# A change to a kernel

A Trainium2 kernel in raw Bass. Each change is traced through the code before it is run; then its result is given, and at the end why.

## The kernel

This version passes the check below. Parts that the changes do not touch are left out, as marked.

~~~python
from contextlib import ExitStack
import concourse.bass as bass
from concourse import mybir
ALU = mybir.AluOpType
ACT = mybir.ActivationFunctionType
F32 = mybir.dt.float32
F16 = mybir.dt.float16
I32 = mybir.dt.int32
U32 = mybir.dt.uint32
AX = mybir.AxisListType
RMAX = bass.bass_isa.ReduceOp.max
P = 128
TOP = 14
EXPONENT = 0x7F800000
TINY = 2.0 ** -100
LN_SCALE = 2.0 ** 10
# ... lines 17 to 22 stand in the diff
        self.eng, self.sem, self.per, self.n = eng, sem, per, 0
        self.base = call * per + start
    def step(self, instruction):
        instruction.then_inc(self.sem, 1)
        self.n += 1
        assert self.n <= self.per
    def wait(self):
        self.eng.wait_ge(self.sem, self.base + self.n)
    def link(self, instruction):
        self.step(instruction)
        self.wait()
# ... lines 34 to 39 left out
def cutter(arena):
    off = [0]
    def take(shape, dtype, at=None):
        n = 1
        for s in shape:
            n *= s
        words = n * (2 if dtype == F16 else 4) // 4
        a = off[0] if at is None else at
        if at is None:
            off[0] += words
        assert a + words <= arena.shape[1], (a + words, arena.shape)
        v = arena[:, a:a + words]
        if dtype != F32:
            v = v.bitcast(dtype)
        names = "abcdef"[:len(shape)]
        if len(shape) > 1:
            v = v.rearrange(f"p ({' '.join(names)}) -> p {' '.join(names)}",
                            **{names[i]: shape[i] for i in range(1, len(shape))})
        return v
    return take, off
class ExpertWeights:
    CH = 8
    SK = 6
    def __init__(self, nc, st, arena, at, w1, b1, w2):
        def sem(name):
            return st.enter_context(nc.semaphore(name))
        self.w1, self.b1, self.w2 = w1, b1, w2
        self.E, self.D, self.F = E, D, F = w1.shape
        self.KD, self.KF = D // P, F // P
        take, _ = cutter(arena[:, at:])
        self.w1s = take([2, self.KD * F], F16)
        self.w2s = None
        self.raw = take([self.KD * F], F32)
        self.b1n, self.b1T = take([P], F32), take([P], F32)
        self.mw, self.mw4, self.mb = take([1], F32), take([4], F32), take([1], F32)
        self.wp2, self.s1, self.s2, self.inv1, self.inv2, self.hb, self.hp2, self.sh = (
            take([1], F32) for _ in range(8))
        self.en = take([E], F32)
        self.b1_loaded, self.b1_turned, self.en_made, self.init = (
            sem(s) for s in ("b1_loaded", "b1_turned", "en_made", "init3"))
        self.raw_loaded = [sem(f"raw_loaded_{c}") for c in range(4)]
        self.mx_step, self.mx_all, self.s_step, self.s_hi, self.s_lo = (
            sem(s) for s in ("wmx_step", "wmx_all", "s_step", "s_hi", "s_lo"))
        self.pool_passed = sem("pool_passed_w")
    def load(self, sp, e, second):
        D, F, KF = self.D, self.F, self.KF
        for c in range(4):
            if second:
                src = self.w2[bass.ds(e, 1), c * (F // 4):(c + 1) * (F // 4), :]\
                    .rearrange("o (j p) d -> p (o j) d", p=P)
                dst = self.raw.rearrange("p (j d) -> p j d", d=D)[:, c * (KF // 4):(c + 1) * (KF // 4), :]
            else:
                src = self.w1[bass.ds(e, 1), c * P:(c + 1) * P, :].rearrange("o p f -> (o p) f")
                dst = self.raw[:, c * F:(c + 1) * F]
            sp.dma_start(dst, src).then_inc(self.raw_loaded[c], 16)
    def reduce_max(self, pool, u):
        pool.wait_ge(self.mx_step, 5 * (u + 1))
        apart(pool, self.pool_passed)
        pool.partition_all_reduce(self.mw, self.mw, P, RMAX).then_inc(self.mx_all, 1)
    def max_part(self, dve, u, c):
# ... lines 100 to 103 left out
        s.step(dve.tensor_reduce(self.mw4[:, c:c + 1], self.raw[:, c * n:(c + 1) * n], AX.X, ALU.max,
                                 apply_absolute_value=True))
# ... lines 106 to 108 left out
    def scales(self, dve, u, second):
        s = Steps(dve, self.s_step, u, self.SK)
        mw, wp2, hp2, hb = self.mw, self.wp2, self.hp2, self.hb
        dve.wait_ge(self.mx_all, u + 1)
        s.link(dve.tensor_scalar(mw, mw, TINY, None, ALU.max))
        s.link(dve.tensor_scalar(wp2.bitcast(I32), mw.bitcast(I32), EXPONENT, None, ALU.bitwise_and))
        if second:
            s.step(dve.tensor_scalar(self.s2.bitcast(I32), wp2.bitcast(I32), -1, float((254 + TOP) << 23),
                                     ALU.mult, ALU.add))
            s.link(dve.tensor_scalar(self.inv2, wp2, hp2[:, 0:1], 2.0 ** (-2 * TOP), ALU.mult, ALU.mult))
            s.n += 2
            dve.sem_inc(self.s_step, 2)
        else:
            s.step(dve.tensor_scalar(self.s1.bitcast(I32), wp2.bitcast(I32), -1, float((254 + TOP) << 23),
                                     ALU.mult, ALU.add))
            s.link(dve.scalar_tensor_tensor(out=hb, in0=mw, scalar=float(self.D), in1=self.mb, op0=ALU.mult,
                                            op1=ALU.add))
            s.link(dve.tensor_scalar(hp2.bitcast(I32), hb.bitcast(I32), EXPONENT, None, ALU.bitwise_and))
            dve.tensor_scalar(self.inv1, wp2, 2.0 ** -TOP / LN_SCALE, None, ALU.mult)
            s.link(dve.tensor_scalar(self.sh.bitcast(I32), hp2.bitcast(I32), -1, float((254 + TOP) << 23),
                                     ALU.mult, ALU.add))
    def split(self, second):
        return (self.w2s, self.s2) if second else (self.w1s, self.s1)
    def high_part(self, act, u, c, second):
# ... lines 133 to 136 left out
        act.mul(w[:, 0, c * n:(c + 1) * n], self.raw[:, c * n:(c + 1) * n], sc[:, 0:1]).then_inc(self.s_hi, 1)
    def low_part(self, dve, u, c, second):
        n = self.KD * self.F // self.CH
        w, sc = self.split(second)
        dve.wait_ge(self.s_hi, self.CH * u + c + 1)
# ... lines 142 to 148 stand in the diff
    IB = 256
    NB = NI // IB
# ... lines 151 to 168 stand in the diff
    Mb = take([2, IB], F32)
    L = take([2, IB], F32)
# ... lines 171 to 177 stand in the diff
    at = off[0]
    hq = take([KD, IB], F32)
    ch = take([2, 2, D], F16, at)
    feat = take([2, 2, KD, IB], F16)
    e32 = take([KD, IB], F32)
    w1b = take([D], F32)
# ... lines 184 to 187 left out
    ew, ewt = take([NI // P], F32), take([QT], F32)
# ... lines 189 to 199 left out
    hc, wtot, cinv_g, cscale_g = hc_out["hc"], hc_out["wtot"], hc_out["ctx_inv"], hc_out["ctx_scale"]
# ... lines 201 to 206 left out
    with ExitStack() as st:
        def sem(name):
            return st.enter_context(nc.semaphore(name))
        const_loaded, made, tail_zero, tail_loaded, setup = (sem(s) for s in (
# ... lines 211 to 214 left out
        ctx_loaded = [sem(f"ctx_loaded_{g}") for g in range(GROUPS)]
        g_step, g_all, q_all = (sem(s) for s in ("g_step", "g_all", "q_all"))
        c_hi, c_lo, c_kept, ct_done, ct_act, ct_dve = (sem(s) for s in (
            "c_hi", "c_lo", "c_kept", "ct_done", "ct_act", "ct_dve"))
        x_loaded, ln_step, ln_sd, ln_hi, ln_t, et_ready, et_out, q_step, q_hi = (sem(s) for s in (
            "x_loaded", "ln_step", "ln_sd", "ln_hi", "ln_t", "et_ready", "et_out", "q_step", "q_hi"))
        qk_done, scores_ready, max_done, sub_done, exp_done, hi_done, p_ready, slot_free, av_done = (
            sem(s) for s in ("qk_done", "scores_ready", "max_done", "sub_done", "exp_done",
                             "hi_done", "p_ready", "slot_free", "av_done"))
        merge_done, mT_done, dg_step, mb_done, mb_ready, lsum_done, acc_step = (sem(s) for s in (
            "merge_done", "mT_done", "dg_step", "mb_done", "mb_ready", "lsum_done", "acc_step"))
        rows_blank = sem("rows_blank")
        f_hi, f_eh, f_lo, f_out = (sem(s) for s in ("f_hi", "f_eh", "f_lo", "f_out"))
        hc_step, hc_w, e_step = (sem(s) for s in ("hc_step", "hc_w", "e_step"))
        sp_passed, dve_passed = sem("sp_passed"), sem("dve_passed")
        block = st.enter_context(nc.Block())
        LK = 5 * QT + 2
        QK = QT * (KD + 2)
        ACK, HK, EK, DK = KD + 1, 5, 2 * KD, 2 * QT + 2
        @block.sync
        def _(sp):
            def load_x(b):
                sp.dma_start(xs, x[bass.ds(b * IB, IB), :].rearrange("(q p) d -> p q d", p=P))\
                    .then_inc(x_loaded, 16)
# ... lines 239 to 252 left out
            for g in range(GROUPS):
                sp.dma_start(raw[:, g * GT:(g + 1) * GT, :],
                             ctx[g * GT * P:(g + 1) * GT * P, :].rearrange("(j p) d -> p j d", p=P))\
                    .then_inc(ctx_loaded[g], 16)
                if g == 0:
                    with nc.allow_non_contiguous_dma("two columns of w_sim, once"):
                        for n in (1, 2):
                            sp.dma_start(wcol[:, n - 1, :], w_sim[n * D:(n + 1) * D].rearrange("(k p) -> p k", p=P))\
# ... lines 261 to 266 stand in the diff
            sp.dma_start(rows.rearrange("(t p) c -> p t c", p=P), bcast(blank, rows.shape[0] // P))\
                .then_inc(rows_blank, 16)
            for b in range(2):
                sp.wait_ge(ln_step, LK * (b + 1))
                load_x(b + 1)
                store_e(b)
            with sp.Fori(2, NB - 1) as b:
                sp.wait_ge(ln_step, LK * (b + 1))
                load_x(b + 1)
                store_e(b)
# ... lines 277 to 283 stand in the diff
        def _(pool):
            pool.memset(raw[:, JT - 1, :], 0.0).then_inc(tail_zero, 1)
            pool.memset(onesf, 1.0).then_inc(made, 1)
            pool.memset(identf, 0.0).then_inc(made, 1)
            pool.memset(pad, NEVER).then_inc(made, 1)
            pool.memset(zero, 0.0).then_inc(made, 1)
            pool.memset(lneps, LN_EPS / LN_SCALE ** 2).then_inc(made, 1)
            pool.memset(blank, 0.0).then_inc(made, 1)
            pool.wait_ge(made, 6)
            pool.iota(blank[:, D:D + 1].bitcast(U32), pattern=[[0, 1]], base=NI, channel_multiplier=0)\
                .then_inc(made, 1)
            pool.memset(pad[0:JR, :], 0.0).then_inc(made, 1)
            pool.affine_select(out=identf, in_=identf, compare_op=ALU.not_equal, fill=1.0, base=0,
                               pattern=[[-1, P]], channel_multiplier=1).then_inc(made, 1)
            pool.wait_ge(setup, 5)
# ... lines 299 to 304 stand in the diff
                s = Steps(dve, ln_step, b, LK)
                dve.wait_ge(x_loaded, 16 * b + 16)
                for q in range(QT):
                    s.step(dve.bn_stats(stats[:, q, :], xs[:, q, :]))
# ... lines 309 to 377 left out
            def subtract(a):
                dve.tensor_tensor(slot_of(a), slot_of(a), bcast(Mb[:, 0, :], 2), ALU.subtract)\
                   .then_inc(sub_done, 1)
            def low_and_sum(a, first):
                dve.wait_ge(hi_done, a + 1)
                pr = prob[:, bass.ds(a % 3, 1)].rearrange("p o s h i -> p (o s) h i")
                dve.scalar_tensor_tensor(out=pr[:, 1], in0=slot_of(a), scalar=P_SCALE, in1=pr[:, 0],
                                         op0=ALU.mult, op1=ALU.subtract).then_inc(p_ready, 1)
                if first:
                    dve.tensor_copy(L, slot_of(a)).then_inc(slot_free, 1)
                else:
                    dve.wait_ge(slot_free, SLOTS + a)
                    dve.tensor_tensor(L, L, slot_of(a), ALU.add).then_inc(slot_free, 1)
# ... lines 391 to 402 left out
            def take_acc(c):
                s = Steps(dve, acc_step, c, ACK)
                dve.wait_ge(lsum_done, c + 1)
                s.link(dve.reciprocal(R, psL))
                dve.wait_ge(av_done, NP * (c + 1) + 3)
                for k in range(KD):
                    s.step(dve.scalar_tensor_tensor(out=hq[:, k, :], in0=psA[:, k, :], scalar=1 / P_SCALE,
                                                    in1=R, op0=ALU.mult, op1=ALU.mult))
# ... lines 411 to 440 left out
            def pool_update(c):
                s = Steps(dve, hc_step, c, HK)
                s.n = 3
                dve.wait_ge(e_step, EK * (c + 1))
# ... lines 445 to 449 left out
            def iteration(b, first=False, last=False, norms=True):
# ... lines 451 to 469 left out
                for t in range(NP):
# ... lines 471 to 494 left out
                    if norms:
                        if t in (8, 11):
                            query(b + 1, (t - 8) // 3)
                        if t in (10, 12):
# ... lines 499 to 504 stand in the diff
            dve.memset(wtot, 0.0).then_inc(setup, 1)
            dve.wait_ge(made, 9)
            dve.tensor_copy(ident, identf).then_inc(setup, 1)
            dve.wait_ge(const_loaded, 64)
            dve.tensor_reduce(wmx, wcol, AX.X, ALU.max, apply_absolute_value=True).then_inc(setup, 1)
            norm_stats(0)
            s = Steps(dve, setup, 0, 11)
# ... lines 512 to 521 left out
            for g in range(GROUPS):
                dve.wait_ge(ctx_loaded[g], 16)
                dve.tensor_reduce(cmax[:, g * GT:(g + 1) * GT], raw[:, g * GT:(g + 1) * GT, :], AX.X, ALU.max,
                                  apply_absolute_value=True)
# ... lines 526 to 530 left out
            dve.tensor_reduce(cmax[:, JT - 1:JT], raw[:, JT - 1, :], AX.X, ALU.max,
                              apply_absolute_value=True).then_inc(setup, 1)
# ... lines 533 to 553 left out
            running_max(0, NP - 1)
# ... lines 555 to 557 left out
            iteration(1, first=True)
            with dve.Fori(2, NB - 1) as b:
# ... lines 560 to 566 stand in the diff
        @block.scalar
        def _(act):
# ... lines 569 to 580 left out
            def norm_sd(b):
                act.wait_ge(ln_step, LK * b + 2 * QT)
                act.activation(sd, mv[:, :, 1], ACT.Sqrt, bias=lneps[:, 0:1], scale=1 / LN_SCALE ** 2)\
                   .then_inc(ln_sd, 1)
            def norm_hi(b):
                for q in range(QT):
                    act.wait_ge(ln_step, LK * b + 2 * QT + 2 + q)
                    act.copy(eh[:, q, 0, :], xs[:, q, :]).then_inc(ln_hi, 1)
            def norm_turned(b, q, old):
                if old and q == 0:
                    act.wait_ge(et_out, 16 * (b - 1))
                    act.wait_ge(e_step, EK * (b - 1))
                et = eT[:, bass.ds(b % 2, 1)].rearrange("p o s k i -> p (o s k) i")
                act.wait_ge(ln_t, QT * b + q + 1)
                act.copy(et[:, :, q * P:(q + 1) * P], psE).then_inc(et_ready, 1)
            def query_hi(b, q, old):
                if old and q == 0:
                    act.wait_ge(qk_done, NP * b)
                act.wait_ge(q_step, QK * b + (KD + 2) * q + KD + 1)
                act.copy(qT[:, 0, :, q * P:(q + 1) * P], es).then_inc(q_hi, 1)
            def scores(b, t):
                n = b * NP + t
                act.wait_ge(qk_done, n + 1)
# ... lines 604 to 629 left out
            def iteration(b, first=False, last=False, norms=True):
# ... lines 631 to 646 left out
                act.activation(wrow, Mb[:, 1, :], ACT.Exp, bias=neg[:, 0:1], accum_out=ws).then_inc(hc_w, 1)
                for t in range(NP):
# ... lines 649 to 653 left out
                    if norms:
# ... lines 655 to 659 left out
                            norm_turned(b + 1, (t - 6) // 4, True)
                        if t in (9, 12):
# ... lines 662 to 667 stand in the diff
            norm_hi(0)
            for q in range(QT):
# ... lines 670 to 686 left out
            scores(0, NP - 1)
            for q in range(QT):
                query_hi(1, q, True)
            iteration(1, first=True)
            with act.Fori(2, NB - 1) as b:
# ... lines 692 to 697 stand in the diff
        @block.tensor
        def _(pe):
            def turn_e(b, q):
                pe.wait_ge(ln_step, LK * b + 3 * QT + 2 + q)
# ... lines 702 to 706 left out
                mm.then_inc(ln_t, 1)
# ... lines 708 to 716 left out
            def scores(b, t):
# ... lines 718 to 725 left out
                mm.then_inc(qk_done, 1)
# ... lines 727 to 737 left out
            def sums(c):
                pe.wait_ge(slot_free, SLOTS + NP * (c + 1))
# ... lines 740 to 795 left out
            iteration(1, first=True)
            with pe.Fori(2, NB - 1) as b:
                iteration(b)
# ... lines 799 to 836 stand in the diff
    lg, ex, gt = take([QT, E], F32), take([QT, E], F32), take([QT, E], F32)
    lm, lsum, lr = take([QT], F32), take([QT], F32), take([QT], F32)
    m8, ix = take([QT, 8], F32), take([QT, 8], U32)
    ixf = take([2, QT], F32)
    oh = take([2, QT, E], F32)
    mask = take([QT, E], F16)
    count = take([E], F32)
    base, pos, ohp = take([QT, E], F32), take([QT, E], F32), take([2, QT, E], F32)
    pk, kp, dst, away = (take([2, QT], F32) for _ in range(4))
    dsti = [take([2, QT], U32) for _ in range(2)]
    wk, wsum, wi = take([2, QT], F32), take([QT], F32), take([QT], F32)
# ... lines 848 to 854 stand in the diff
    psK = ps[:, 4, 0:2 * QT * E].rearrange("p (n e) -> p n e", e=E)
    psB = ps[:, 4, 0:P]
# ... lines 857 to 866 stand in the diff
            "counted"))
        sent, row_free = [[sem(f"{name}_{v}") for v in range(2)] for name in ("sent", "row_free")]
        sp_passed, dve_passed, pool_passed = (sem(f"{e}_passed_2") for e in ("sp", "dve", "pool"))
        block = st.enter_context(nc.Block())
        YK = 2 * QT + 2 * QT + 1 + 2 * QT
        R1 = 9 + 2 * QT
# ... lines 873 to 884 stand in the diff
                             feats[bass.ds(b, 1)].rearrange("o p f c -> (o p) (f c)")).then_inc(f_loaded[v], 16)
                sp.dma_start(x2[v], x[bass.ds(b * IB, IB), :].rearrange("(q p) d -> p q d", p=P))\
                    .then_inc(x_loaded[v], 16)
            def store(b, v, n):
                sp.wait_ge(y_step, YK * b + 2 * QT)
                apart(sp, sp_passed)
                sp.dma_start(x1_out[bass.ds(b * IB, IB), :].rearrange("(q p) d -> p q d", p=P), x2[v])\
# ... lines 892 to 898 stand in the diff
                for v in range(2):
                    store(2 * n + v, v, n)
# ... lines 901 to 903 left out
                    load(2 * n + v + 2, v)
# ... lines 905 to 907 left out
        def _(pool):
            pool.memset(lneps, LN_EPS / LN_SCALE ** 2).then_inc(made, 1)
            pool.memset(trif, 1.0).then_inc(made, 1)
            pool.iota(tok, pattern=[[P, NI // P]], base=0, channel_multiplier=1).then_inc(made, 1)
            pool.iota(iota8, pattern=[[1, E]], base=0, channel_multiplier=0,
                      allow_small_or_imprecise_dtypes=True).then_inc(made, 1)
            pool.wait_ge(made, 4)
            pool.affine_select(out=trif, in_=trif, compare_op=ALU.is_gt, fill=0.0, base=0,
# ... lines 916 to 923 stand in the diff
            pool.partition_all_reduce(ew.mb, ew.mb, P, RMAX).then_inc(ew.en_made, 1)
            def send(n):
# ... lines 926 to 942 left out
        def _(dve):
# ... lines 944 to 993 left out
            def route_2(c, v, n):
# ... lines 995 to 1013 left out
                s.link(dve.tensor_tensor(wsum, wk[:, 0, :], wk[:, 1, :], ALU.add))
                s.link(dve.tensor_scalar(wsum, wsum, 1e-6, None, ALU.max))
                s.link(dve.reciprocal(wi, wsum))
                s.link(dve.tensor_scalar(wi, wi, tf[:, 0:1], None, ALU.mult))
                info = row[v][:, :, D:D + 4]
                s.step(dve.tensor_copy(info[:, :, 0:1].bitcast(U32).rearrange("p q o -> p (q o)"),
                                       tok[:, bass.ds(c * QT, QT)]))
# ... lines 1021 to 1076 stand in the diff
                if routed:
                    route_1(b - 1)
                y_part(b, v, 1)
# ... lines 1080 to 1090 stand in the diff
                body(2 * n + 1, 1, n)
            dve.wait_ge(ew.en_made, 2)
            for n in range(NB // 2 - LAST, NB // 2):
                for v in range(2):
                    body(2 * n + v, v, n)
                    m = 2 * (n - NB // 2 + LAST) + v
# ... lines 1097 to 1101 left out
                    if m == 1:
                        ew.scales(dve, 0, False)
            route_1(NB - 1)
# ... lines 1105 to 1117 stand in the diff
                    for q in range(QT):
                        act.wait_ge(turned, QT * c + q + 1)
                        act.copy(xT[:, q].rearrange("p s k i -> p (s k) i"), psR[q]).then_inc(xt_ready, 1)
                    act.wait_ge(r_step, RK * c + 3)
                    act.activation(ex, lg, ACT.Exp).then_inc(e_done, 1)
                act.wait_ge(y_step, YK * b + 4 * QT)
                act.activation(sd, mv[:, :, 1], ACT.Sqrt, bias=lneps[:, 0:1], scale=1 / LN_SCALE ** 2)\
                   .then_inc(sd_done, 1)
                act.wait_ge(row_free[v], n + 1)
                for q in range(QT):
                    act.wait_ge(y_step, YK * b + 4 * QT + 2 + q)
                    act.copy(halves[v][:, q, 0:D], xn[:, q, :]).then_inc(hi_done, 1)
# ... lines 1130 to 1135 left out
            act.wait_ge(made, 5)
# ... lines 1137 to 1141 left out
            for n in range(NB // 2 - LAST, NB // 2):
                for v in range(2):
                    body(2 * n + v, v, n)
                    m = 2 * (n - NB // 2 + LAST) + v
                    if m >= 2:
                        for c in (2 * m - 4, 2 * m - 3):
                            ew.high_part(act, 0, c, False)
# ... lines 1149 to 1160 stand in the diff
                if part == 1:
                    mm.then_inc(y_done, 1)
# ... lines 1163 to 1170 left out
            def router(c):
                pe.wait_ge(xt_ready, QT * (c + 1))
                for q in range(QT):
                    for k in range(KD):
                        for s, r in ((0, 0), (0, 1), (1, 0)):
                            mm = pe.matmul(psG[:, q, :], xT[:, q, s, k, :], wrs[:, k, r, :],
                                           start=(k + s + r == 0), stop=(k == KD - 1 and s == 1))
                mm.then_inc(logits, 1)
            def counts(c):
                pe.wait_ge(r_step, RK * c + R1)
                pe.matmul(psK[:, 0:QT, :], tri, mask, start=True, stop=True)
# ... lines 1182 to 1201 stand in the diff
                body(2 * n + 1, 1, n)
            turn_rows(NB - 1, 1)
            router(NB - 1)
            counts(NB - 1)
def experts(nc, ps, arena, cst, ew, b2, rows, out):
    E, D, F, KD, KF, CH, SK = ew.E, ew.D, ew.F, ew.KD, ew.KF, ew.CH, ew.SK
# ... lines 1208 to 1212 left out
    take, _ = cutter(arena[:, :EARLY])
# ... lines 1214 to 1230 left out
    with ExitStack() as st:
        def sem(name):
            return st.enter_context(nc.semaphore(name))
        x_loaded, x_turned, xt_ready, a_step = (sem(s) for s in ("rows_loaded", "x_turned", "xt3_ready", "a_step"))
        h_done, g_done, h_hi, h_lo = (sem(s) for s in ("h_done", "g_done", "h_hi", "h_lo"))
        o_done, o_bias, o_scaled, added, b2_loaded = (sem(s) for s in (
            "o_done", "o_bias", "o_scaled", "added", "b2_loaded"))
        sp_passed = sem("sp_passed_3")
# ... lines 1239 to 1241 left out
        def _(sp):
            def load_rows(e):
                sp.dma_start(Xr, rows[bass.ds(e * CAP, CAP), :].rearrange("(t p) c -> p t c", p=P))\
                    .then_inc(x_loaded, 16)
# ... lines 1246 to 1264 left out
        def _(pool):
            def add_rows(e, more=True):
                for t in range(ST):
                    pool.wait_ge(o_scaled, ST * e + t + 1)
                    apart(pool, ew.pool_passed)
                    pool.indirect_dma_start(
                        out=out, out_offset=bass.IndirectOffsetOnAxis(ap=tk[1][:, t:t + 1], axis=0),
                        in_=oa[t % 2], in_offset=None, bounds_check=NT - 1, oob_is_err=False,
                        compute_op=ALU.add).then_inc(added, 16)
# ... lines 1274 to 1282 left out
        def _(dve):
# ... lines 1284 to 1339 left out
        def _(act):
# ... lines 1341 to 1344 left out
            def layer_1(e):
                for f in range(KF):
# ... lines 1347 to 1355 left out
                    act.mul(hT[:, f, 0, :], h32[f % 2], sh[:, 0:1]).then_inc(h_hi, 1)
                    if 5 <= f < 5 + CH:
                        ew.high_part(act, 2 * e + 1, f - 5, True)
            def layer_2(e, more=True):
                for t in range(ST):
# ... lines 1361 to 1369 left out
                    act.mul(oa[t % 2], o32[t % 2], al[1][:, t:t + 1]).then_inc(o_scaled, 1)
# ... lines 1371 to 1378 left out
        def _(pe):
            def turn(e, t):
                if t >= 2:
                    pe.wait_ge(xt_ready, ST * e + t - 1)
                elif t == 0:
                    pe.wait_ge(x_loaded, 16 * (e + 1))
# ... lines 1385 to 1425 left out
def gated_layer(nc, x, ctx, g_x, g_f, w_sim, b_sim, w_qv, b_qv, w_r, b_r, w1, b1, w2, b2, out):
    x, ctx, out = (a.rearrange("o n d -> (o n) d") for a in (x, ctx, out))
    NI, D = x.shape
    E = w_r.shape[1]
    CAP = max(1, int(1.25 * NI / E))
    ROW = D + 4
    with ExitStack() as st:
        def sbuf(name, shape, dtype):
            return st.enter_context(nc.sbuf_tensor(name, shape, dtype))[:]
        arena = sbuf("arena", [P, 52400], F32)
        cst = {"ident": sbuf("ident", [P, P], F16), "identf": sbuf("identf", [P, P], F32),
               "onesf": sbuf("onesf", [P, P], F32)}
        pooled = sbuf("pooled", [P, 8], F32)
        hc = {"hc": pooled[:, 0:4], "wtot": pooled[:, 4:5], "ctx_inv": pooled[:, 5:6], "ctx_scale": pooled[:, 6:7]}
# ... lines 1440 to 1448 stand in the diff
def kernel(**inputs):
    import numpy as np
# ... lines 1451 to 1462 left out
~~~

## The check

Each version is built for the chip and then run in the instruction-level simulator with its race detector on. The run must end, and the outputs must be finite and agree with the reference within bounds. A version can fail by a data race, a semaphore race, a deadlock, NaN or inf, wrong values, a read of memory that it has not written, or a refusal by the build. The simulator fills memory that was never written with NaN and refuses most reads of bytes that still belong to an earlier tile.

## Change 1, to the kernel above

~~~diff
--- before.py
+++ after.py
@@ -17,6 +17,7 @@
 P_SCALE = 2.0 ** 15
 LN_EPS = 1e-5
 EARLY = 30000
+SMALL = 51700
 NEVER = -1e30
 class Steps:
     def __init__(self, eng, sem, call, per, start=0):
@@ -142,7 +143,118 @@
         dve.scalar_tensor_tensor(out=w[:, 1, c * n:(c + 1) * n], in0=self.raw[:, c * n:(c + 1) * n],
                                  scalar=sc[:, 0:1], in1=w[:, 0, c * n:(c + 1) * n], op0=ALU.mult,
                                  op1=ALU.subtract).then_inc(self.s_lo, 1)
-def attention(nc, ps, arena, cst, x, ctx, w_sim, b_sim, feats, rows, hc_out):
+class MergeOperands:
+    def __init__(self, nc, st, arena, at, NB, w_qv, b_qv, g_x, g_f, w_r, b_r, hc):
+        def sem(name):
+            return st.enter_context(nc.semaphore(name))
+        self.w_qv, self.b_qv, self.g_x, self.g_f, self.w_r, self.b_r, self.hc = w_qv, b_qv, g_x, g_f, w_r, b_r, hc
+        self.D = D = w_qv.shape[1]
+        self.KD = KD = D // P
+        self.FT = FT = 3 * KD
+        E = w_r.shape[1]
+        take, off = cutter(arena)
+        self.W = take([4 * KD, D], F32)
+        self.Wt = take([FT, 2, D], F16)
+        self.ft0 = take([3, 2, KD, 256], F16)
+        self.x20 = take([2, D], F32, off[0] + 2 * 2 * KD * 256 // 2 - 3 * KD * 256)
+        self.end = off[0] + 2 * 2 * KD * 256 // 2 - 3 * KD * 256 + 2 * D
+        take, _ = cutter(arena[:, at:])
+        self.bqb, self.brb = take([D], F32), take([E], F32)
+        self.wr, self.wrs = take([KD, E], F32), take([KD, 2, E], F16)
+        self.mx = take([5], F32)
+        self.u, self.up2, self.sig, self.rp2, self.rsc = (take([1], F32) for _ in range(5))
+        self.sc3 = take([3], F32)
+        self.cY, self.cR, self.tx, self.tf, self.rw = (take([1], F32) for _ in range(5))
+        self.gx, self.gf = take([1], F32), take([1], F32)
+        self.hcn = take([KD], F32)
+        self.t1 = take([2], F32)
+        self.w_loaded = [sem(f"w_loaded_{n}") for n in range(4)]
+        self.p_loaded, self.mx_done, self.mx_router, self.mx_all, self.prep, self.w_hi, self.w_lo, self.t_done = (
+            sem(s) for s in ("p_loaded", "mx_done", "mx_router", "mx_all", "prep", "w_hi", "w_lo", "t_done"))
+        self.f_loaded = [sem("f_loaded_0"), sem("f_loaded_1")]
+        self.x_loaded = [sem("x2_loaded_0"), sem("x2_loaded_1")]
+    def load_small(self, sp):
+        sp.dma_start(self.bqb, self.b_qv.partition_broadcast(P)).then_inc(self.p_loaded, 16)
+        sp.dma_start(self.brb, self.b_r.partition_broadcast(P)).then_inc(self.p_loaded, 16)
+        sp.dma_start(self.gx, self.g_x.partition_broadcast(P)).then_inc(self.p_loaded, 16)
+        sp.dma_start(self.gf, self.g_f.partition_broadcast(P)).then_inc(self.p_loaded, 16)
+        sp.dma_start(self.wr, self.w_r.rearrange("(k p) e -> p k e", p=P)).then_inc(self.p_loaded, 16)
+    def load_weights(self, sp):
+        for n in range(4):
+            part = slice(n * self.KD, (n + 1) * self.KD)
+            sp.dma_start(self.W[:, part, :], self.w_qv.rearrange("(c p) d -> p c d", p=P)[:, part, :])\
+                .then_inc(self.w_loaded[n], 16)
+    def sum_part(self, act, n):
+        act.wait_ge(self.w_loaded[n], 16)
+        size = self.KD * self.D
+        act.activation(self.Wt.rearrange("p c s d -> p (c s d)")[:, 0:size],
+                       self.W.rearrange("p c d -> p (c d)")[:, n * size:(n + 1) * size], ACT.Abs,
+                       accum_out=self.mx[:, n:n + 1]).then_inc(self.mx_done, 1)
+    def max_router(self, dve):
+        dve.wait_ge(self.p_loaded, 80)
+        dve.tensor_reduce(self.mx[:, 4:5], self.wr.rearrange("p k e -> p (k e)"), AX.X, ALU.max,
+                          apply_absolute_value=True).then_inc(self.mx_router, 1)
+    def reduce_max(self, pool):
+        pool.wait_ge(self.mx_router, 1)
+        pool.wait_ge(self.mx_done, 4)
+        pool.partition_all_reduce(self.mx, self.mx, P, RMAX).then_inc(self.mx_all, 1)
+    def scales(self, dve):
+        mx, t1, u, up2, sig, sc3, rp2, rsc, wr, wrs = (
+            self.mx, self.t1, self.u, self.up2, self.sig, self.sc3, self.rp2, self.rsc, self.wr, self.wrs)
+        cinv = self.hc["ctx_inv"]
+        dve.wait_ge(self.mx_all, 1)
+        s = Steps(dve, self.prep, 0, 40)
+        s.link(dve.scalar_tensor_tensor(out=t1[:, 0:1], in0=mx[:, 3:4], scalar=32.0, in1=mx[:, 0:1],
+                                        op0=ALU.mult, op1=ALU.add))
+        s.link(dve.tensor_scalar(t1[:, 0:1], t1[:, 0:1], 1 / LN_SCALE, TINY, ALU.mult, ALU.max))
+        s.link(dve.scalar_tensor_tensor(out=t1[:, 1:2], in0=mx[:, 2:3], scalar=32.0, in1=mx[:, 1:2],
+                                        op0=ALU.mult, op1=ALU.max))
+        s.link(dve.scalar_tensor_tensor(out=u, in0=t1[:, 1:2], scalar=cinv, in1=t1[:, 0:1],
+                                        op0=ALU.mult, op1=ALU.max))
+        s.link(dve.tensor_scalar(up2.bitcast(I32), u.bitcast(I32), EXPONENT, None, ALU.bitwise_and))
+        s.link(dve.tensor_scalar(sig.bitcast(I32), up2.bitcast(I32), -1, float((254 + TOP) << 23),
+                                 ALU.mult, ALU.add))
+        s.step(dve.tensor_scalar(sc3[:, 0:1], sig, 1 / LN_SCALE, None, ALU.mult))
+        s.step(dve.tensor_scalar(sc3[:, 1:2], sig, cinv, None, ALU.mult))
+        s.step(dve.tensor_scalar(sc3[:, 2:3], sig, cinv, 32.0, ALU.mult, ALU.mult))
+        s.link(dve.tensor_scalar(t1[:, 0:1], mx[:, 4:5], TINY, None, ALU.max))
+        s.link(dve.tensor_scalar(rp2.bitcast(I32), t1[:, 0:1].bitcast(I32), EXPONENT, None, ALU.bitwise_and))
+        s.step(dve.tensor_scalar(self.cR, rp2, 2.0 ** -TOP / LN_SCALE, None, ALU.mult))
+        s.link(dve.tensor_scalar(rsc.bitcast(I32), rp2.bitcast(I32), -1, float((254 + TOP) << 23),
+                                 ALU.mult, ALU.add))
+        s.link(dve.tensor_scalar(wrs[:, :, 0, :], wr, rsc[:, 0:1], None, ALU.mult))
+        s.step(dve.scalar_tensor_tensor(out=wrs[:, :, 1, :], in0=wr, scalar=rsc[:, 0:1], in1=wrs[:, :, 0, :],
+                                        op0=ALU.mult, op1=ALU.subtract))
+        self.steps = s.n
+    def fold_hc(self, dve):
+        s = Steps(dve, self.prep, 0, 40)
+        s.n = self.steps
+        s.link(dve.reciprocal(self.rw, self.hc["wtot"]))
+        s.link(dve.tensor_scalar(self.hcn, self.hc["hc"], self.rw[:, 0:1], 1 / LN_SCALE, ALU.mult, ALU.mult))
+        for k in range(self.KD):
+            s.step(dve.scalar_tensor_tensor(out=self.W[:, k, :], in0=self.W[:, 3 * self.KD + k, :],
+                                            scalar=self.hcn[:, k:k + 1], in1=self.W[:, k, :], op0=ALU.mult,
+                                            op1=ALU.add))
+        self.steps = s.n
+    def factors(self, dve):
+        s = Steps(dve, self.prep, 0, 40)
+        s.n = self.steps
+        dve.wait_ge(self.t_done, 2)
+        s.step(dve.tensor_scalar(self.cY, self.up2, self.tx[:, 0:1], 2.0 ** -TOP, ALU.mult, ALU.mult))
+        s.step(dve.tensor_scalar(self.bqb, self.bqb, self.tx[:, 0:1], None, ALU.mult))
+    def gates(self, act):
+        act.wait_ge(self.p_loaded, 80)
+        act.activation(self.tx, self.gx, ACT.Tanh).then_inc(self.t_done, 1)
+        act.activation(self.tf, self.gf, ACT.Tanh).then_inc(self.t_done, 1)
+    def high(self, act, k, ready):
+        act.wait_ge(self.prep, ready)
+        act.mul(self.Wt[:, k, 0, :], self.W[:, k, :], self.sc3[:, k // self.KD:k // self.KD + 1]).then_inc(self.w_hi, 1)
+    def low(self, dve, k):
+        dve.wait_ge(self.w_hi, k + 1)
+        dve.scalar_tensor_tensor(out=self.Wt[:, k, 1, :], in0=self.W[:, k, :],
+                                 scalar=self.sc3[:, k // self.KD:k // self.KD + 1],
+                                 in1=self.Wt[:, k, 0, :], op0=ALU.mult, op1=ALU.subtract).then_inc(self.w_lo, 1)
+def attention(nc, ps, arena, cst, x, ctx, w_sim, b_sim, feats, rows, hc_out, mg):
     D = x.shape[1]
     KD = D // P
     NI, J = x.shape[0], ctx.shape[0]
@@ -151,18 +263,21 @@
     QT = IB // P
     JT = -(-J // P)
     NP = JT // 2
+    FT = mg.FT
     JR = J - (JT - 1) * P
     AHEAD = 5
     SLOTS = NP + AHEAD
     assert JT == 2 * NP
     take, off = cutter(arena)
     ctxT = take([2, KD, JT * P], F16)
+    qT = take([2, KD, IB], F16)
+    eT = take([2, 2, KD, IB], F16)
+    xs = take([QT, D], F32)
+    assert off[0] == mg.end
     S = take([SLOTS, 2, IB], F32)
     at = off[0]
     ctxN = take([JT, 2, D], F16)
     raw = take([JT, D], F32, at)
-    eT = take([2, 2, KD, IB], F16)
-    qT = take([2, KD, IB], F16)
     prob = take([3, 2, 2, IB], F16)
     M = take([2, IB], F32)
     Mc = take([IB], F32)
@@ -171,7 +286,6 @@
     R = take([IB], F32)
     wrow = take([IB], F32)
     dg = take([2, QT, P], F32)
-    xs = take([QT, D], F32)
     eh = take([QT, 2, D], F16)
     es = take([KD, P], F32)
     ehs = take([2, IB], F32)
@@ -261,6 +375,7 @@
                                 .then_inc(const_loaded, 16)
                     sp.dma_start(w1b, w_sim[0:D].partition_broadcast(P)).then_inc(const_loaded, 16)
                     sp.dma_start(bs, b_sim.partition_broadcast(P)).then_inc(const_loaded, 16)
+            mg.load_small(sp)
             sp.wait_ge(tail_zero, 1)
             sp.dma_start(raw[0:JR, JT - 1, :], ctx[(JT - 1) * P:J, :]).then_inc(tail_loaded, 16)
             sp.wait_ge(made, 9)
@@ -277,7 +392,14 @@
                 store_f(b - 2)
             store_f(NB - 3)
             store_e(NB - 1)
+            sp.wait_ge(qk_done, NP * NB)
+            mg.load_weights(sp)
             store_f(NB - 2)
+            sp.wait_ge(e_step, EK * NB)
+            sp.dma_start(mg.ft0.rearrange("p f s k i -> p (f s k i)"), feats[0].rearrange("p f c -> p (f c)"))\
+                .then_inc(mg.f_loaded[0], 16)
+            sp.wait_ge(ln_step, LK * NB)
+            sp.dma_start(mg.x20, x[0:IB, :].rearrange("(q p) d -> p q d", p=P)).then_inc(mg.x_loaded[0], 16)
             store_f(NB - 1)
             sp.wait_ge(rows_blank, 16)
         @block.gpsimd
@@ -299,6 +421,7 @@
             pool.partition_all_reduce(wmx, wmx, P, RMAX).then_inc(q_all, 1)
             pool.wait_ge(g_step, 1)
             pool.partition_all_reduce(gmax, gmax, P, RMAX).then_inc(g_all, 1)
+            mg.reduce_max(pool)
         @block.vector
         def _(dve):
             def norm_stats(b):
@@ -499,6 +622,13 @@
                             query_lo(b + 1, (t - 10) // 2)
                     if not last and t + AHEAD < NP:
                         running_max(b, t + AHEAD)
+                    if last:
+                        if t == 6:
+                            mg.max_router(dve)
+                        if t == 9:
+                            mg.scales(dve)
+                        if t == 10:
+                            mg.fold_hc(dve)
             dve.sem_inc(slot_free, SLOTS)
             dve.memset(top, NEVER).then_inc(setup, 1)
             dve.memset(hc, 0.0).then_inc(setup, 1)
@@ -560,7 +690,11 @@
                 iteration(b)
             iteration(NB - 1, norms=False)
             iteration(NB, last=True, norms=False)
-            take_acc(NB - 1)
+            for k in range(FT):
+                mg.low(dve, k)
+                if k == FT // 2:
+                    take_acc(NB - 1)
+                    mg.factors(dve)
             for k in range(KD):
                 products(NB - 1, k)
                 lows(NB - 1, k)
@@ -662,6 +796,8 @@
                             query_hi(b + 1, (t - 9) // 3, True)
                     if not last and t + AHEAD < NP:
                         scores(b, t + AHEAD)
+                    if last and 4 <= t < 8:
+                        mg.sum_part(act, t - 4)
             act.sem_inc(scores_ready, 2)
             act.wait_ge(made, 9)
             norm_sd(0)
@@ -692,6 +828,10 @@
                 iteration(b)
             iteration(NB - 1, norms=False)
             iteration(NB, last=True, norms=False)
+            for k in range(FT):
+                mg.high(act, k, mg.steps)
+                if k == 2:
+                    mg.gates(act)
             for k in range(KD):
                 high_hq(NB - 1, k)
                 high_eh(NB - 1, k)
@@ -799,38 +939,28 @@
             iteration(NB - 1, norms=False)
             iteration(NB, last=True, norms=False)
             sums(NB - 1)
-def merge_and_route(nc, ps, arena, cst, x, w_qv, b_qv, g_x, g_f, w_r, b_r, feats, rows, x1_out, hc_in, ew):
+def merge_and_route(nc, ps, arena, cst, x, feats, rows, x1_out, mg, ew):
     D = x.shape[1]
     KD = D // P
     NI = x.shape[0]
     IB = 256
     NB, QT = NI // IB, IB // P
-    E = w_r.shape[1]
+    E = ew.E
     CAP = rows.shape[0] // E
     NS = E * CAP
-    FT = 3 * KD
+    FT = mg.FT
     ROW = rows.shape[1]
     LAST = 3
     assert ew.CH == 4 * LAST - 4
     FAR = 8192.0
-    take, _ = cutter(arena[:, :EARLY])
-    Wt = take([FT, 2, D], F16)
-    ft = [take([3, 2, KD, IB], F16) for _ in range(2)]
-    W = take([4 * KD, D], F32)
-    x2 = [take([QT, D], F32) for _ in range(2)]
+    take, _ = cutter(arena[:, mg.end:EARLY])
+    Wt = mg.Wt
+    ft = [mg.ft0, take([3, 2, KD, IB], F16)]
+    x2 = [mg.x20, take([QT, D], F32)]
     xn = take([QT, D], F32)
     row = [take([QT, ROW], F32) for _ in range(2)]
     halves = [r.bitcast(F16) for r in row]
     xT = take([QT, 2, KD, P], F16)
-    bqb, brb = take([D], F32), take([E], F32)
-    wr, wrs = take([KD, E], F32), take([KD, 2, E], F16)
-    mx = take([5], F32)
-    u, up2, sig, rp2, rsc = (take([1], F32) for _ in range(5))
-    sc3 = take([3], F32)
-    cY, cR, tx, tf, rw = (take([1], F32) for _ in range(5))
-    gx, gf = take([1], F32), take([1], F32)
-    hcn = take([KD], F32)
-    t1 = take([2], F32)
     stats, mv, sd, rs = take([QT, 6], F32), take([QT, 2], F32), take([QT], F32), take([QT], F32)
     lneps = take([1], F32)
     iota8, tok = take([E], F32), take([NI // P], U32)
@@ -848,7 +978,7 @@
     tri, ones = take([P], F16), take([P], F16)
     trif = take([P], F32)
     ident = cst["ident"]
-    hc, wtot, cinv, cscale = hc_in["hc"], hc_in["wtot"], hc_in["ctx_inv"], hc_in["ctx_scale"]
+    bqb, brb, wrs, cY, cR, tf = mg.bqb, mg.brb, mg.wrs, mg.cY, mg.cR, mg.tf
     psY = [ps[:, 0:2, :], ps[:, 6:8, :]]
     psR = [ps[:, n, :].bitcast(F16).rearrange("p (c i) -> p c i", i=P) for n in (2, 5)]
     psG = ps[:, 3, 0:QT * E].rearrange("p (i e) -> p i e", e=E)
@@ -857,10 +987,8 @@
     with ExitStack() as st:
         def sem(name):
             return st.enter_context(nc.semaphore(name))
-        w_loaded, p_loaded, made, mx_done, mx_all, prep, w_hi, w_lo, t_done = (sem(s) for s in (
-            "w_loaded", "p_loaded", "made2", "mx_done", "mx_all", "prep", "w_hi", "w_lo", "t_done"))
-        f_loaded = [sem("f_loaded_0"), sem("f_loaded_1")]
-        x_loaded = [sem("x2_loaded_0"), sem("x2_loaded_1")]
+        made, start = sem("made2"), sem("start")
+        f_loaded, x_loaded = mg.f_loaded, mg.x_loaded
         x_stored = [sem("x1_stored_0"), sem("x1_stored_1")]
         y_done, y_step, sd_done, hi_done, turned, xt_ready, logits, e_done, r_step, counted = (sem(s) for s in (
             "y_done", "y_step", "sd_done", "row_hi", "turned", "xt_ready", "logits", "e_done", "r_step",
@@ -873,12 +1001,6 @@
         RK = R1 + 17 + QT
         @block.sync
         def _(sp):
-            sp.dma_start(W, w_qv.rearrange("(c p) d -> p c d", p=P)).then_inc(w_loaded, 16)
-            sp.dma_start(bqb, b_qv.partition_broadcast(P)).then_inc(p_loaded, 16)
-            sp.dma_start(brb, b_r.partition_broadcast(P)).then_inc(p_loaded, 16)
-            sp.dma_start(gx, g_x.partition_broadcast(P)).then_inc(p_loaded, 16)
-            sp.dma_start(gf, g_f.partition_broadcast(P)).then_inc(p_loaded, 16)
-            sp.dma_start(wr, w_r.rearrange("(k p) e -> p k e", p=P)).then_inc(p_loaded, 16)
             sp.dma_start(ew.b1n, ew.b1.rearrange("e (f p) -> (e f) p", p=P)).then_inc(ew.b1_loaded, 16)
             def load(b, v):
                 sp.dma_start(ft[v].rearrange("p f s k i -> p (f s k i)"),
@@ -892,7 +1014,6 @@
                     .then_inc(x_stored[v], 16)
                 sp.wait_ge(x_stored[v], 16 * (n + 1))
                 apart(sp, sp_passed)
-            load(0, 0)
             load(1, 1)
             ew.load(sp, 0, False)
             with sp.Fori(0, NB // 2 - 1) as n:
@@ -916,8 +1037,6 @@
                                pattern=[[1, P]], channel_multiplier=-1).then_inc(made, 1)
             pool.sem_inc(row_free[0], 1)
             pool.sem_inc(row_free[1], 1)
-            pool.wait_ge(mx_done, 5)
-            pool.partition_all_reduce(mx, mx, P, RMAX).then_inc(mx_all, 1)
             pool.iota(ew.en, pattern=[[1, E]], base=0, channel_multiplier=0,
                       allow_small_or_imprecise_dtypes=True).then_inc(ew.en_made, 1)
             pool.wait_ge(ew.init, 1)
@@ -1021,56 +1140,14 @@
                 s.step(dve.tensor_tensor(info[:, :, 1:3], wk.rearrange("p k q -> p q k"), spread(wi, 2), ALU.mult))
                 s.step(dve.tensor_copy(info[:, :, 3], ixf[:, 0, :]))
                 assert s.n == RK, (s.n, RK)
-            dve.wait_ge(w_loaded, 16)
-            dve.wait_ge(p_loaded, 80)
-            for n in range(4):
-                dve.tensor_reduce(mx[:, n:n + 1], W[:, n * KD:(n + 1) * KD, :].rearrange("p c d -> p (c d)"),
-                                  AX.X, ALU.max, apply_absolute_value=True).then_inc(mx_done, 1)
-            dve.tensor_reduce(mx[:, 4:5], wr.rearrange("p k e -> p (k e)"), AX.X, ALU.max,
-                              apply_absolute_value=True).then_inc(mx_done, 1)
-            dve.wait_ge(mx_all, 1)
-            s = Steps(dve, prep, 0, 40)
-            s.link(dve.scalar_tensor_tensor(out=t1[:, 0:1], in0=mx[:, 3:4], scalar=32.0, in1=mx[:, 0:1],
-                                            op0=ALU.mult, op1=ALU.add))
-            s.link(dve.tensor_scalar(t1[:, 0:1], t1[:, 0:1], 1 / LN_SCALE, TINY, ALU.mult, ALU.max))
-            s.link(dve.scalar_tensor_tensor(out=t1[:, 1:2], in0=mx[:, 2:3], scalar=32.0, in1=mx[:, 1:2],
-                                            op0=ALU.mult, op1=ALU.max))
-            s.link(dve.scalar_tensor_tensor(out=u, in0=t1[:, 1:2], scalar=cinv, in1=t1[:, 0:1],
-                                            op0=ALU.mult, op1=ALU.max))
-            s.link(dve.tensor_scalar(up2.bitcast(I32), u.bitcast(I32), EXPONENT, None, ALU.bitwise_and))
-            s.link(dve.tensor_scalar(sig.bitcast(I32), up2.bitcast(I32), -1, float((254 + TOP) << 23),
-                                     ALU.mult, ALU.add))
-            s.step(dve.tensor_scalar(sc3[:, 0:1], sig, 1 / LN_SCALE, None, ALU.mult))
-            s.step(dve.tensor_scalar(sc3[:, 1:2], sig, cinv, None, ALU.mult))
-            s.step(dve.tensor_scalar(sc3[:, 2:3], sig, cinv, 32.0, ALU.mult, ALU.mult))
-            s.link(dve.tensor_scalar(t1[:, 0:1], mx[:, 4:5], TINY, None, ALU.max))
-            s.link(dve.tensor_scalar(rp2.bitcast(I32), t1[:, 0:1].bitcast(I32), EXPONENT, None, ALU.bitwise_and))
-            s.step(dve.tensor_scalar(cR, rp2, 2.0 ** -TOP / LN_SCALE, None, ALU.mult))
-            s.link(dve.tensor_scalar(rsc.bitcast(I32), rp2.bitcast(I32), -1, float((254 + TOP) << 23),
-                                     ALU.mult, ALU.add))
-            s.link(dve.tensor_scalar(wrs[:, :, 0, :], wr, rsc[:, 0:1], None, ALU.mult))
-            s.step(dve.scalar_tensor_tensor(out=wrs[:, :, 1, :], in0=wr, scalar=rsc[:, 0:1], in1=wrs[:, :, 0, :],
-                                            op0=ALU.mult, op1=ALU.subtract))
-            s.link(dve.reciprocal(rw, wtot))
-            s.link(dve.tensor_scalar(hcn, hc, rw[:, 0:1], 1 / LN_SCALE, ALU.mult, ALU.mult))
-            for k in range(KD):
-                s.step(dve.scalar_tensor_tensor(out=W[:, k, :], in0=W[:, 3 * KD + k, :], scalar=hcn[:, k:k + 1],
-                                                in1=W[:, k, :], op0=ALU.mult, op1=ALU.add))
-            dve.wait_ge(t_done, 2)
-            s.step(dve.tensor_scalar(cY, up2, tx[:, 0:1], 2.0 ** -TOP, ALU.mult, ALU.mult))
-            s.step(dve.tensor_scalar(bqb, bqb, tx[:, 0:1], None, ALU.mult))
             dve.wait_ge(made, 5)
+            s = Steps(dve, start, 0, 5)
             s.step(dve.tensor_copy(tri, trif))
             s.step(dve.memset(ones, 1.0))
             s.step(dve.memset(count, 0.0))
             for v in range(2):
                 s.step(dve.memset(row[v][:, :, D:D + 4], 0.0))
-            ready = s.n
             s.wait()
-            for k in range(FT):
-                dve.wait_ge(w_hi, k + 1)
-                dve.scalar_tensor_tensor(out=Wt[:, k, 1, :], in0=W[:, k, :], scalar=sc3[:, k // KD:k // KD + 1],
-                                         in1=Wt[:, k, 0, :], op0=ALU.mult, op1=ALU.subtract).then_inc(w_lo, 1)
             def body(b, v, n, routed=True):
                 dve.wait_ge(x_loaded[v], 16 * (n + 1))
                 y_part(b, v, 0)
@@ -1080,11 +1157,11 @@
                 norm_part(b, v, n)
                 if routed:
                     route_2(b - 1, 1 - v, n if v else n - 1)
+            body(0, 0, 0, routed=False)
             dve.wait_ge(ew.b1_loaded, 16)
             dve.tensor_reduce(ew.mb, ew.b1n, AX.X, ALU.max, apply_absolute_value=True).then_inc(ew.init, 1)
             dve.wait_ge(ew.b1_turned, 1)
             dve.tensor_copy(ew.b1T, psB).then_inc(ew.init, 1)
-            body(0, 0, 0, routed=False)
             body(1, 1, 0)
             with dve.Fori(1, NB // 2 - LAST) as n:
                 body(2 * n, 0, n)
@@ -1105,13 +1182,6 @@
             route_2(NB - 1, 1, NB // 2 - 1)
         @block.scalar
         def _(act):
-            act.wait_ge(p_loaded, 80)
-            act.activation(tx, gx, ACT.Tanh).then_inc(t_done, 1)
-            act.activation(tf, gf, ACT.Tanh).then_inc(t_done, 1)
-            for k in range(FT):
-                if k == 0:
-                    act.wait_ge(prep, 17 + KD)
-                act.mul(Wt[:, k, 0, :], W[:, k, :], sc3[:, k // KD:k // KD + 1]).then_inc(w_hi, 1)
             def body(b, v, n, routed=True):
                 if routed:
                     c = b - 1
@@ -1149,12 +1219,10 @@
             tail(NB - 1)
         @block.tensor
         def _(pe):
-            def merge(b, v, q, part, first=False, old=True):
+            def merge(b, v, q, part, old):
                 if old and part == 0:
                     pe.wait_ge(y_step, YK * (b - 2) + 2 * q + 2)
                 for k in range(part * FT // 2, (part + 1) * FT // 2):
-                    if first:
-                        pe.wait_ge(w_lo, k + 1)
                     for s, r in ((0, 0), (0, 1), (1, 0)):
                         mm = pe.matmul(psY[v][:, q, :], ft[v][:, k // KD, s, k % KD, q * P:(q + 1) * P], Wt[:, k, r, :],
                                        start=(k + s + r == 0), stop=(k == FT - 1 and s == 1))
@@ -1182,20 +1250,19 @@
                 pe.matmul(psK[:, QT:2 * QT, :], ones, mask, start=True, stop=True).then_inc(counted, 1)
             def body(b, v, n, routed=True, old=True):
                 pe.wait_ge(f_loaded[v], 16 * (n + 1))
-                merge(b, v, 0, 0, not routed, old)
-                merge(b, v, 0, 1, not routed, old)
+                merge(b, v, 0, 0, old)
+                merge(b, v, 0, 1, old)
                 if routed:
                     turn_rows(b - 1, 1 - v)
-                merge(b, v, 1, 0, not routed, old)
+                merge(b, v, 1, 0, old)
                 if routed:
                     router(b - 1)
-                merge(b, v, 1, 1, not routed, old)
+                merge(b, v, 1, 1, old)
                 if routed:
                     counts(b - 1)
+            body(0, 0, 0, routed=False, old=False)
             pe.wait_ge(ew.b1_loaded, 16)
             pe.transpose(psB, ew.b1n, cst["identf"]).then_inc(ew.b1_turned, 1)
-            pe.wait_ge(prep, 24 + KD)
-            body(0, 0, 0, routed=False, old=False)
             body(1, 1, 0, old=False)
             with pe.Fori(1, NB // 2) as n:
                 body(2 * n, 0, n)
@@ -1440,9 +1507,10 @@
         ps = st.enter_context(nc.psum_tensor("ps", [P, 8, 512], F32))
         feats = nc.dram_tensor("feats", [NI // 256, P, 3, 2048], F16, kind="Internal").ap()
         rows = nc.dram_tensor("rows", [E * CAP, ROW], F32, kind="Internal").ap()
-        attention(nc, ps, arena, cst, x, ctx, w_sim, b_sim, feats, rows, hc)
+        mg = MergeOperands(nc, st, arena, SMALL, NI // 256, w_qv, b_qv, g_x, g_f, w_r, b_r, hc)
+        attention(nc, ps, arena[:, :SMALL], cst, x, ctx, w_sim, b_sim, feats, rows, hc, mg)
         ew = ExpertWeights(nc, st, arena, EARLY, w1, b1, w2)
-        merge_and_route(nc, ps, arena, cst, x, w_qv, b_qv, g_x, g_f, w_r, b_r, feats, rows, out, hc, ew)
+        merge_and_route(nc, ps, arena, cst, x, feats, rows, out, mg, ew)
         experts(nc, ps, arena, cst, ew, b2, rows, out)
 _INS = ['x', 'ctx_1024', 'g_xattn', 'g_ffn', 'L0_xattn_w_sim', 'L0_xattn_b_sim', 'L0_xattn_W_qv', 'L0_xattn_b_qv',
         'L0_ffn_w_router', 'L0_ffn_b_router', 'L0_ffn_w1', 'L0_ffn_b1', 'L0_ffn_w2', 'L0_ffn_b2']
~~~

### Trace

1. The diff in order.
- `SMALL = 51700` is added as a word offset.
- `MergeOperands` takes W, Wt, ft0 and x20 from the arena's start, small operands from `SMALL`, and creates 16 semaphores.
- `attention` moves qT, eT and xs to just after ctxT and asserts `off[0] == mg.end`.
- SP gains `load_small`, `load_weights`, and DMAs into ft0 and x20.
- Pool gains `mg.reduce_max`.
- Vector gains `max_router`, `scales`, `fold_hc`, the `low` loop and `factors`.
- Scalar gains `sum_part`, the `high` loop and `gates`.
- `merge_and_route` loses its own operands, preparation and `load(0, 0)`. It takes `ft[0]`, `x2[0]` and the semaphores from mg, and body 0 moves ahead of the b1 work.
- `gated_layer` passes `arena[:, :SMALL]` and mg.

2. Shapes. The feats declaration gives `3, 2048` F16 elements per row, and 2048 = 2·KD·256, so KD = 4 and D = 512. `transpose(psB, ew.b1n, ...)` with a 128-row b1n gives E·F = 16384, which E = 8, F = 2048 fits. FT = 12.

3. Small area. bqb is 512 words, brb 8, wr 32, wrs 32, and mx, five scalars, sc3, five scalars, gx/gf, hcn and t1 add 5+5+3+5+2+4+2 = 26. The total is 610, so 51700 + 610 = 52310, under 52400 by 90 words (360 bytes). Attention is cut to 51700 words; its left-out takes keep that total from being formed. ExpertWeights runs from 30000 over about 8192 + 8192 + 300 words, to about 46700. It does not reach 51700.

4. Large area. In words, W is 16·512 = 8192, at 0..8192. Wt is 12·2·512 F16 = 6144, at 8192..14336. ft0 is 3·2·4·256 F16 = 6144 elements = 3072 words, at 14336..17408. So `off[0]` = 17408. The start of x20 is `off[0] + 2 * 2 * KD * 256 // 2 - 3 * KD * 256` = 17408 + 2048 − 3072 = 16384, and its size is 1024. So x20 is 16384..17408, and `self.end` = 17408 + 2048 − 3072 + 1024 = 17408.

5. Does the assert hold? In attention, ctxT is 2·4·JT·128/2 = 512·JT, qT is 1024, eT 2048 and xs 1024. The sum equals 17408 when JT = 26, NP = 13. The loops use t up to 12, which fits NP = 13. The value of J is not printed, but 26 is the consistent reading. Then ctxT is 0..13312, qT 13312..14336, eT 14336..16384 and xs 16384..17408. Thus W and Wt cover ctxT and qT, x20 is exactly xs, and ft0 covers eT and xs together.

6. Do ft0 and x20 share bytes? ft0 is viewed [3, 2, 4, 256]; plane f occupies 1024 words. Plane 0 is 14336..15360, plane 1 is 15360..16384 and plane 2 is 16384..17408. Plane 2 is precisely x20. Both are live together: PE's body 0 reads `ft[v][:, k // KD, ...]` with k // KD = 2 for k = 8..11, and Vector's body 0 waits on `x_loaded[v]`, the semaphore of the x20 load; SP's store then writes `x2[v]` to x1_out. One region holds two tiles.

7. Does anything order the two writes? SP runs `dma_start(mg.ft0..., feats[0])...then_inc(mg.f_loaded[0], 16)`, then `sp.wait_ge(ln_step, LK * NB)`, then `dma_start(mg.x20, ...)`. SP waits on ln_step, not on f_loaded[0]. ln_step is raised by Vector's norm of block NB−1, which predates the e_step work of that block, so the wait is already met. The Trainium skill's DMA page says DMAs through one engine or queue are not ordered in their writes and that only the completion semaphore orders them. Both DMAs are thus in flight onto partitions 0..127, words 16384..17408. Nothing orders them.

8. Could a later wait separate the readers? PE's body 0 waits only `f_loaded[0] ≥ 16`, then reads plane 2. No printed PE wait before that read names x_loaded[0]. Even when both loads land first, the last one leaves its bytes for both tiles: features would be x read as F16, or x1 would be features read as F32.

9. ft0 against eT. `store_e(NB - 1)` reads eT by DMA shortly before. SP then waits `qk_done` and `e_step`, of which neither printed line counts et_out. Any et_out wait of SP lies in left-out lines, so this stays open.

10. W over ctxT. `sp.wait_ge(qk_done, NP * NB)` precedes `load_weights`; mm.then_inc(qk_done) is on the score matmuls, and 13·NB is the total over all blocks. Readers of ctxT and qT on PE are the scores, so those writes are ordered. `sum_part` writes its Abs scratch to Wt words 8192..9216 after w_loaded, which follows qk_done.

11. mx. Scalar writes columns 0..3 with `accum_out`, Vector writes column 4, and Pool waits `mx_router ≥ 1` and `mx_done ≥ 4`. Every column is written first. Sums instead of maxima only enlarge u, costing about nine bits of a split F16 pair; no overflow follows.

12. prep. `scales` counts 6 links, 3 steps, 2 links, 1 step, 2 links, 1 step = 15; `fold_hc` adds 2 + 4 = 21. Scalar's block is traced after Vector's, and `factors` does not store its count, so `mg.steps` = 21, equal to the old `17 + KD`. `fold_hc` needs W, and mx_all implies mx_done 4, hence all four loads.

13. Removed waits. `first` with `w_lo` and `prep 24 + KD` go; the preparation now ends inside attention's block, before the next Block. f_loaded[0] and x_loaded[0] begin at 16, matching `16 * (n + 1)` for n = 0, so dropping `load(0, 0)` balances.

14. Space of the merge. From 17408 to 30000 there are 12592 words; ft[1] 3072, x2[1] 1024, xn 1024, row 2064 and xT 1024 make 8208, and the rest is small. This fits.

15. Weighing. The layout, waits and counts of the preparation hold, apart from the open eT question. The x20 offset lies wholly inside ft0, and two DMAs write the same 1024 words per partition with no completion wait between them. That holds on every schedule and comes before any output comparison; wrong values would follow it. The forecast is a data race.

Verdict before the run: it fails with a data race (chance of passing: 4 in 100).

### Result

The version failed with a data race.

~~~text
RaceCondition: Single-core race (core 0)
WRITE(arena) without proper synchronization with prior op WRITE(arena) that updates f_loaded_0 to 16, but this WRITE only waited on f_loaded_0 >= 0. Both are SDMA packets (numbered per (queue, engine) ring, over the whole run, in the order their producers registered them): prior is packets on HWDGE queue of SP (qSPDynamicHW) engines 0,1,2,3,4,5,6,7,8,9,10,11,12,13,14,15 (#67 on engine 0); current is packets on HWDGE queue of SP (qSPDynamicHW) engines 0,1,2,3,4,5,6,7,8,9,10,11,12,13,14,15 (#68 on engine 0): same ring (engine 0), but no packet from #67 up to (not including) #68 carries DMB or WB [cut]
Prior Instruction I-163 :  SP DMACopy wait:S[e_step]>=128 out=[dt.float16@arena_set+28672:[[104800, 128], [1, 6144]]] in=[dt.float16@feats_set:[[6144, 128], [1, 6144]]] queue=qSPDynamicHW mode=Copy oob_is_err=True cce_op=AluOpType.bypass single_packet=False ant_dge_precooked=True  update:S[f_loaded_0]+=16
Current Instruction I-165 :  SP DMACopy wait:S[ln_step]>=192 out=[dt.float32@arena_set+16384:[[52400, 128], [512, 2], [1, 512]]] in=[dt.float32@in_x_set:[[512, 128], [65536, 2], [1, 512]]] queue=qSPDynamicHW mode=Copy oob_is_err=True cce_op=AluOpType.bypass single_packet=False ant_dge_precooked=True  update:S[x2_loaded_0]+=16
~~~

## Trying a fix

Steps 6 and 7 found this fault: prior I-163 starts at half-word 28672, word 14336, and reaches 17408; current I-165 writes from word 16384, ft0's plane 2. x20 needs its own 1024 words; eh supplies them without a larger total.

~~~diff
--- before.py
+++ after.py
@@ -157,6 +157,6 @@
         self.Wt = take([FT, 2, D], F16)
         self.ft0 = take([3, 2, KD, 256], F16)
-        self.x20 = take([2, D], F32, off[0] + 2 * 2 * KD * 256 // 2 - 3 * KD * 256)
-        self.end = off[0] + 2 * 2 * KD * 256 // 2 - 3 * KD * 256 + 2 * D
+        self.x20 = take([2, D], F32)
+        self.end = off[0]
         take, _ = cutter(arena[:, at:])
         self.bqb, self.brb = take([D], F32), take([E], F32)
@@ -274,4 +274,5 @@
     eT = take([2, 2, KD, IB], F16)
     xs = take([QT, D], F32)
+    eh = take([QT, 2, D], F16)
     assert off[0] == mg.end
     S = take([SLOTS, 2, IB], F32)
@@ -287,5 +288,4 @@
     wrow = take([IB], F32)
     dg = take([2, QT, P], F32)
-    eh = take([QT, 2, D], F16)
     es = take([KD, P], F32)
     ehs = take([2, IB], F32)
~~~

x20 becomes 17408..18432, exactly eh, beyond ft0, and both sides end at 18432. Moving eh leaves attention's total unchanged; merge keeps 11568 words. The turns that read eh raise ln_t before eT is filled, so the waits in front of the loads likely cover them. Left for risk are the left-out et_out waits on eT and a fault in the later blocks that the race hid. Chance of passing: 77 in 100.

The patched version passed the check.

The pass confirms that the separate range closes the race; the patched version was not run on a chip. The patch cures the fault, with no order added and no overlap of loads given up. `sp.wait_ge(ln_step, LK * NB)` still stands after the ft0 load, which now alone covers xs, and could go before it. That eh's readers are ordered before the x20 load rests partly on left-out lines, as the forecast's "likely" says.

## Why change 1 failed

The rule comes from the Trainium skill's DMA page: writes of two DMAs on one queue are not ordered by the queue, and a wait on the first one's completion semaphore orders them. A wait on `f_loaded[0]` alone would still have left two live tiles on the same bytes.

Before the change `ft` and `x2` were separate takes, and `load(0, 0)` filled them, so their two DMAs needed no order.

A chip would be harmed: both tiles are live for body 0, so whichever write lands last replaces either x20 or plane 2 of ft0.

The trace in hindsight. Steps 4, 6 and 7 decided it and hold.

Step 11's "about nine bits" is an estimate: a sum over 2048 values can exceed its maximum by up to eleven.

Step 8's pair, PE against the x20 load, is not named by any run; in the patched version the two share no bytes, since x20 leaves ft0. Step 9's doubt over eT rested on left-out lines; the patched version keeps ft0 over eT and passed the simulator, which does not settle it for a chip.

To carry over. When buffers are placed by hand-computed offsets to overlay an earlier phase, write each one's word range and check that tiles live together do not overlap, then that each load is ordered after whatever last used those words; where that was a DMA's write, waiting for the full count of its completion semaphore gives that order, and being on the same queue does not.
